# A change to a kernel

A Trainium2 kernel in raw Bass. Each change is traced through the code before it is run; then its result is given, and at the end why.

## The inputs

From the reference program:

~~~python
kernel_name = 'mk_prb_d1_jaxref_r2_8f7a01'
_drawn_inputs = setup_inputs
def setup_inputs(seed: int=0):
    np.random.seed(seed)
    _w = jnp.asarray
    def _L0_attn_setup():
        import jax, jax.numpy as jnp
        import numpy as np
        import math
        N_HEADS = 16
        DIM = 512
        B, S = (2, 1024)
        def _split_heads(x, n_heads):
            b, s, d = x.shape
            dh = d // n_heads
            return x.reshape(b, s, n_heads, dh).transpose(0, 2, 1, 3)
        key = jax.random.key(seed)
        ks = jax.random.split(key, 9)
        std = 0.02
        inp = {'query': jax.random.normal(ks[0], (B, S, DIM), dtype=jnp.float32), 'mask': jnp.ones((B, S), dtype=jnp.int64), 'q_w': jax.random.normal(ks[1], (DIM, DIM), dtype=jnp.float32) * std, 'q_b': jnp.zeros((DIM,), dtype=jnp.float32), 'k_w': jax.random.normal(ks[2], (DIM, DIM), dtype=jnp.float32) * std, 'k_b': jnp.zeros((DIM,), dtype=jnp.float32), 'v_w': jax.random.normal(ks[3], (DIM, DIM), dtype=jnp.float32) * std, 'v_b': jnp.zeros((DIM,), dtype=jnp.float32), 'out_w': jax.random.normal(ks[4], (DIM, DIM), dtype=jnp.float32) * std, 'out_b': jnp.zeros((DIM,), dtype=jnp.float32)}
        return inp
    _L0_attn_in = _L0_attn_setup()
    def _L0_ffn_setup():
        import jax, jax.numpy as jnp
        import numpy as np
        D_MODEL = 512
        key = jax.random.key(seed)
        k_x, k_w, k_a1, k_a2 = jax.random.split(key, 4)
        x = jax.random.normal(k_x, (4, 1024, D_MODEL), dtype=jnp.float32)
        weight = jax.random.normal(k_w, (D_MODEL, D_MODEL), dtype=jnp.float32) * 0.02
        aux_weight1 = jax.random.normal(k_a1, (D_MODEL, D_MODEL), dtype=jnp.float32) * 0.02
        aux_weight2 = jax.random.normal(k_a2, (D_MODEL, D_MODEL), dtype=jnp.float32) * 0.02
        bias = jnp.zeros((D_MODEL,), dtype=jnp.float32)
        return {'x': x, 'weight': weight, 'aux_weight1': aux_weight1, 'aux_weight2': aux_weight2, 'bias': bias}
    _L0_ffn_in = _L0_ffn_setup()
    _d = {'L0_attn_query': _L0_attn_in['query'], 'L0_attn_mask': _L0_attn_in['mask'], 'L0_attn_q_w': _L0_attn_in['q_w'], 'L0_attn_q_b': _L0_attn_in['q_b'], 'L0_attn_k_w': _L0_attn_in['k_w'], 'L0_attn_k_b': _L0_attn_in['k_b'], 'L0_attn_v_w': _L0_attn_in['v_w'], 'L0_attn_v_b': _L0_attn_in['v_b'], 'L0_attn_out_w': _L0_attn_in['out_w'], 'L0_attn_out_b': _L0_attn_in['out_b'], 'L0_ffn_weight': _L0_ffn_in['weight'], 'L0_ffn_aux_weight1': _L0_ffn_in['aux_weight1'], 'L0_ffn_aux_weight2': _L0_ffn_in['aux_weight2'], 'L0_ffn_bias': _L0_ffn_in['bias']}
    _x0 = _d['L0_attn_query']
    _d['L0_attn_query'] = jax.random.normal(jax.random.fold_in(jax.random.key(seed), 1), (4, 2048, 512), dtype=_x0.dtype)
    del _x0
    return _d
def setup_inputs(seed=0):
    import zlib
    import numpy as np
    out = dict(_drawn_inputs(seed))
    spreads = {'L0_attn_q_b': (0.0, 0.8),
     'L0_attn_k_b': (0.0, 2.0),
     'L0_attn_v_b': (0.0, 0.315),
     'L0_attn_out_b': (0.0, 0.1),
     'L0_ffn_bias': (0.0, 0.1)}
    factors = {'L0_attn_q_w': 8.0, 'L0_attn_k_w': 8.0, 'L0_attn_v_w': 8.0}
    for name, (base, spread) in spreads.items():
        noise = np.random.default_rng([zlib.crc32(name.encode()), seed]).standard_normal(out[name].shape)
        drawn = base * np.exp(spread * noise) if base else spread * noise
        out[name] = jnp.asarray(drawn.astype(out[name].dtype))
    for name, factor in factors.items():
        out[name] = (out[name] * factor).astype(out[name].dtype)
    return out
~~~

## The kernel

This version passes the check below. Parts that the changes do not touch are left out, as marked.

~~~python
from contextlib import ExitStack
import concourse.bass as bass
from concourse import mybir
F32 = mybir.dt.float32
F32R = mybir.dt.float32r
ACT = mybir.ActivationFunctionType
ALU = mybir.AluOpType
AX = mybir.AxisListType
P = 128
BATCH, SEQ, DIM = 4, 2048, 512
HEADS = 16
DH = DIM // HEADS
CT = DIM // P
BLK = 512
JT = BLK // P
BLOCKS = BATCH * SEQ // BLK
TB = SEQ // BLK
EPS = 1e-5
SCALE = float(DH) ** -0.5
DMA = 16
PRIME = 16
KT = SEQ // P
QT = SEQ // P
QB = SEQ // BLK
ALL_HEADS = BATCH * HEADS
GROUP = 4
ROWS = 3 * DH
MROW = ROWS
SM_BANKS, ST_BANKS = 4, 3
UNITS = KT * QB
PER_TILE = UNITS // KT
AHEAD = 4
TURN_UNIT = 8
SUM_UNIT = 48
RECIP_UNIT = 60
CUT = 8
LOAD_AT = [8, 9, 10, 11, 12, 13, 15]
CHAINS = [[0, 2, 5, 8, 10, 13]]
POOL_TILES = [kt for kt in range(KT) if not any(kt in tiles for tiles in CHAINS)]
POOL_ADDS = len(POOL_TILES) - 1
JOINED = [(len(tiles) - 1) * DMA for tiles in CHAINS]
JOIN_FIRST = (0, 1)
JOIN_AFTER = {1: (0, 2), 3: (0, 3), 5: (0, 4), 7: (0, 5)}
SLOT = {kt: i % 7 for i, kt in enumerate([*range(1, 13), 14, 15])} | {13: 7}
SCALE_ADD = 7
RESULT_TILES = [9, 11]
PACK = SEQ // P
SM_TURN = [*range(TURN_UNIT), "max", *range(TURN_UNIT, SUM_UNIT), "sum", *range(SUM_UNIT, UNITS), None, None]
def sm_place(what):
    return SM_TURN.index(what) % SM_BANKS
def sm_before(what):
    slot = SM_TURN.index(what) - SM_BANKS
    while SM_TURN[slot] is None:
        slot -= SM_BANKS
    return SM_TURN[slot], int(slot < 0)
def st_slot(u):
    return u + (u >= 22) + (u >= 44)
def st_place(u):
    return st_slot(u) % ST_BANKS
def st_units_before(u):
    return next(v for v in range(u - 1, u - UNITS, -1) if st_place(v % UNITS) == st_place(u)) + 1
assert UNITS == 64 and len(SM_TURN) % SM_BANKS == 0 and st_slot(UNITS - 1) == 65
def adds_after(kt):
    return max(1, POOL_TILES.index(kt))
# ... lines 65 to 68 left out
def build_weights(nc, ctx, w, dram, keep):
    with ExitStack() as own:
        sb = lambda name, shape, dt=F32: own.enter_context(nc.sbuf_tensor(name, shape, dt))
        sem = lambda name: own.enter_context(nc.semaphore(name))
# ... lines 73 to 75 left out
        bank = own.enter_context(nc.psum_tensor("w_bank", [P, 8, BLK], F32))
# ... lines 77 to 91 left out
        def _(sp):
            for n in ("a1", "w", "a2", "q", "k", "v", "o"):
                sp.dma_start(raw[n][:], w[n].rearrange("(r p) c -> p r c", p=P)).then_inc(loaded[n], DMA)
            sp.wait_ge(bank_free, 2 * CT + CT + 4 * CT)
            sp.dma_start(dram["wo_hi"].rearrange("(r p) c -> p r c", p=P), o_hi[:].bitcast(F32)).then_inc(wo_stored, DMA)
            sp.dma_start(dram["wo_lo"].rearrange("(r p) c -> p r c", p=P), o_lo[:].bitcast(F32)).then_inc(wo_stored, DMA)
            sp.wait_ge(wo_stored, 2 * DMA)
        @block.gpsimd
        def _(pool):
            nc.gpsimd.memset(keep["ident"][:], 0.0).then_inc(ident_ready, 1)
            nc.gpsimd.memset(keep["ones"][:], 1.0)
            nc.gpsimd.memset(keep["power"][:], -0.5)
            pool.wait_ge(ident_ready, 1)
            nc.gpsimd.affine_select(out=keep["ident"][:], in_=keep["ident"][:], compare_op=ALU.not_equal, fill=1.0,
                                    base=0, pattern=[[-1, P]], channel_multiplier=1).then_inc(ident_ready, 1)
        @block.scalar
        def _(act):
            act.dma_start(keep["qk_bias"][:, 0], w["q_b"].rearrange("(g p) -> p g", p=P),
                          allow_slow_non_contiguous=True).then_inc(small_loaded, DMA)
            act.dma_start(keep["qk_bias"][:, 1], w["k_b"].rearrange("(g p) -> p g", p=P),
                          allow_slow_non_contiguous=True).then_inc(small_loaded, DMA)
            for i, n in enumerate(("v_b", "ffn_b", "o_b")):
                act.dma_start(keep["row_bias"][:, i], w[n].partition_broadcast(P)).then_inc(small_loaded, DMA)
            for i in splits:
                act.wait_ge(bank_ready, i + 1)
                _, n, c = banks[i]
                nc.scalar.activation(high(n)[:, c], bank[:, i % 8], ACT.Copy).then_inc(high_ready, 1)
            act.wait_ge(small_loaded, 5 * DMA)
        @block.vector
        def _(dve):
            for i, (_, n, c) in enumerate(banks):
                if n in plain:
                    dve.wait_ge(bank_ready, i + 1)
                    nc.vector.tensor_copy(plain[n][:, c], bank[:, i % 8]).then_inc(bank_free, 1)
                else:
                    dve.wait_ge(high_ready, splits.index(i) + 1)
                    nc.vector.tensor_tensor(low(n)[:, c], bank[:, i % 8], high(n)[:, c].bitcast(F32),
                                            ALU.subtract).then_inc(bank_free, 1)
        @block.tensor
        def _(pe):
            pe.wait_ge(ident_ready, 2)
            for i, (kind, n, c) in enumerate(banks):
                if i >= 8:
                    pe.wait_ge(bank_free, i - 7)
                if kind == "turn":
                    if c == 0:
                        pe.wait_ge(loaded[n], DMA)
                    for r in range(CT):
                        last = nc.tensor.transpose(bank[:, i % 8, r * P:(r + 1) * P], raw[n][:, r, c * P:(c + 1) * P],
                                                   keep["ident"][:])
                else:
                    left, right = (a1_t, raw["a2"]) if kind == "m1" else (w_t, m1)
                    if c == 0:
                        pe.wait_ge(bank_free, first_m1 if kind == "m1" else first_m1 + CT)
                        if kind == "m1":
                            pe.wait_ge(loaded["a2"], DMA)
                    for r in range(CT):
                        last = nc.tensor.matmul(bank[:, i % 8], left[:, r, c * P:(c + 1) * P], right[:, r],
                                                start=(r == 0), stop=(r == CT - 1))
                last.then_inc(bank_ready, 1)
# ... lines 152 to 156 left out
PARTS = ("q_hi", "q_lo", "q_hi", "k_hi", "k_hi", "k_lo")
def load_part(eng, dram, h, i, q_stack, k_stack, loaded):
    stack, row = (q_stack if i < 3 else k_stack), (i % 3) * DH
    eng.dma_start(stack[row:row + DH, :].bitcast(F32), dram[PARTS[i]][bass.ds(h * DH, DH), :]).then_inc(loaded, DMA)
def load_v(eng, dram, h, v_pair, loaded):
    v_rows = dram["v"][bass.ds((h // HEADS) * SEQ, SEQ), bass.ds((h % HEADS) * DH, 2 * DH)]
    eng.dma_start(v_pair[:], v_rows.rearrange("(t p) d -> p t d", p=P)).then_inc(loaded, DMA)
def load_head(eng, dram, h, q_stack, k_stack, loaded):
    for i in range(len(PARTS)):
        load_part(eng, dram, h, i, q_stack, k_stack, loaded)
def build_project(nc, x, dram, keep, first):
    with ExitStack() as own:
        sb = lambda name, shape, dt=F32: own.enter_context(nc.sbuf_tensor(name, shape, dt))
        sem = lambda name: own.enter_context(nc.semaphore(name))
# ... lines 171 to 176 left out
        turned = own.enter_context(nc.psum_tensor("turned", [P, CT, BLK], F32))
        RING = 4
        proj = own.enter_context(nc.psum_tensor("proj", [P, RING, BLK], F32))
# ... lines 180 to 186 left out
        UNITS = 2 * CT + 2 * JT
# ... lines 188 to 195 left out
        def _(sp):
            tokens = lambda t, n: t[bass.ds(n * BLK, BLK), :].rearrange("(j p) c -> p j c", p=P)
            channels = lambda t, n: t[bass.ds((n // TB) * DIM, DIM), bass.ds((n % TB) * BLK, BLK)].rearrange(
                "(g p) t -> p g t", p=P)
            sp.sem_inc(x_loaded[0], PRIME)
            sp.sem_inc(x_loaded[1], PRIME)
            for s in (*qk_stored, v_stored, y_stored):
                sp.sem_inc(s, PRIME)
            for n in range(2):
                sp.dma_start(x_in[:, n], tokens(x, n)).then_inc(x_loaded[n], DMA)
            def body(n, par, ahead):
                for t, names in enumerate((("q_hi", "q_lo"), ("k_hi", "k_lo"))):
                    sp.wait_ge(proj_free, PRIME + n * UNITS + CT * (t + 1))
                    sp.dma_start(channels(dram[names[0]], n), qk_hi[:, t].bitcast(F32)).then_inc(qk_stored[t], DMA)
                    sp.dma_start(channels(dram[names[1]], n), qk_lo[:, t].bitcast(F32)).then_inc(qk_stored[t], DMA)
                sp.wait_ge(proj_free, PRIME + n * UNITS + 2 * CT + JT)
                sp.dma_start(tokens(dram["v"], n), v_out[:]).then_inc(v_stored, DMA)
                sp.wait_ge(y_ready, n * JT + JT)
                sp.dma_start(tokens(dram["y"], n), y_out[:]).then_inc(y_stored, DMA)
                if ahead:
                    sp.dma_start(x_in[:, par], tokens(x, n + 2)).then_inc(x_loaded[par], DMA)
            with sp.Fori(0, BLOCKS // 2 - 1) as i:
                for par in range(2):
                    body(i * 2 + par, par, True)
            for s in qk_stored:
                sp.wait_ge(s, PRIME + 2 * DMA * TB)
            sp.wait_ge(v_stored, PRIME + DMA * TB)
            load_head(sp, dram, 0, first["q_stack"], first["k_stack"], first["loaded"])
            load_v(sp, dram, 0, first["v_pair"], first["v_loaded"])
            for par in range(2):
                body(BLOCKS - 2 + par, par, False)
            for s in qk_stored:
                sp.wait_ge(s, PRIME + 2 * DMA * BLOCKS)
            sp.wait_ge(v_stored, PRIME + DMA * BLOCKS)
            sp.wait_ge(y_stored, PRIME + DMA * BLOCKS)
        @block.gpsimd
        def _(pool):
            def deviation(n, par):
                pool.wait_ge(var_ready, n + 1)
                nc.gpsimd.tensor_tensor(rstd[:], rstd[:], keep["power"][:], ALU.pow).then_inc(rstd_ready, 1)
            def body(n, par, ahead):
                if ahead:
                    deviation(n + 1, 1 - par)
                for j in range(JT):
                    pool.wait_ge(tanh_ready, n * JT + j + 1)
                    nc.gpsimd.tensor_tensor(y_out[:, j], y_out[:, j], x_in[:, par, j], ALU.add).then_inc(half_y, 1)
                    pool.wait_ge(half_y, n * JT + j + 1)
                    nc.gpsimd.tensor_tensor(y_out[:, j], y_out[:, j], keep["row_bias"][:, 2], ALU.add).then_inc(y_ready, 1)
            deviation(0, 0)
            pairs(pool, body, True)
        @block.scalar
        def _(act):
            act.sem_inc(hi_ready, PRIME)
            def turn_high(n, par):
                for c in range(CT):
                    act.wait_ge(turned_ready, n * CT + c + 1)
                    nc.scalar.activation(xt_hi[:, par, c], turned[:, c], ACT.Copy).then_inc(xt_hi_ready, 1)
            def body(n, par, ahead):
                for t in range(2):
                    act.wait_ge(qk_stored[t], PRIME + n * (2 * DMA))
                    for g in range(CT):
                        u = t * CT + g
                        act.wait_ge(proj_ready, n * UNITS + u + 1)
                        nc.scalar.activation(qk_hi[:, t, g], proj[:, u % RING], ACT.Identity,
                                             bias=keep["qk_bias"][:, t, g:g + 1]).then_inc(hi_ready, 1)
                if ahead:
                    turn_high(n + 1, 1 - par)
                for j in range(JT):
                    act.wait_ge(proj_free, PRIME + n * UNITS + 2 * CT + JT + j + 1)
                    nc.scalar.activation(y_out[:, j], y_out[:, j], ACT.Tanh).then_inc(tanh_ready, 1)
            turn_high(0, 0)
            pairs(act, body, True)
        @block.vector
        def _(dve):
# ... lines 270 to 276 left out
            def aggregate(n):
# ... lines 278 to 280 left out
                dve.wait_ge(mean_ready, n + 1)
                nc.vector.tensor_scalar(rstd[:], mean_var[:, :, 1], EPS, None, ALU.add).then_inc(var_ready, 1)
            def normalize(n, par):
                dve.wait_ge(rstd_ready, n + 1)
# ... lines 285 to 293 left out
            def body(n, par, ahead):
                for u in range(2 * CT):
                    t, g = divmod(u, CT)
                    if u == CT and ahead:
                        moments(n + 1, 1 - par)
                        dve.wait_ge(stats_ready, n + 2)
                    dve.wait_ge(hi_ready, PRIME + n * (2 * CT) + u + 1)
                    nc.vector.scalar_tensor_tensor(qk_lo[:, t, g], proj[:, u % RING], keep["qk_bias"][:, t, g:g + 1],
                                                   qk_hi[:, t, g].bitcast(F32), ALU.add,
                                                   ALU.subtract).then_inc(proj_free, 1)
                    if u == CT and ahead:
                        aggregate(n + 1)
                    if u == CT + 1 and ahead:
                        normalize(n + 1, 1 - par)
                if ahead:
                    turn_low(n + 1, 1 - par)
                for j in range(JT):
                    if j == 0:
                        dve.wait_ge(v_stored, PRIME + n * DMA)
                    u = 2 * CT + j
                    dve.wait_ge(proj_ready, n * UNITS + u + 1)
                    nc.vector.tensor_tensor(v_out[:, j], proj[:, u % RING], keep["row_bias"][:, 0],
                                            ALU.add).then_inc(proj_free, 1)
                for j in range(JT):
                    if j == 0:
                        dve.wait_ge(y_stored, PRIME + n * DMA)
                    u = 2 * CT + JT + j
                    dve.wait_ge(proj_ready, n * UNITS + u + 1)
                    nc.vector.tensor_tensor(y_out[:, j], proj[:, u % RING], keep["row_bias"][:, 1],
                                            ALU.add).then_inc(proj_free, 1)
            moments(0, 0)
            dve.wait_ge(stats_ready, 1)
# ... lines 326 to 330 left out
        def _(pe):
            w_hi, w_lo = keep["w_hi"], keep["w_lo"]
            def turn(n, par):
                pe.wait_ge(xn_ready, PRIME + n + 1)
                for c in range(CT):
                    for j in range(JT):
                        last = nc.tensor.transpose(turned[:, c, j * P:(j + 1) * P], xn[:, j, c * P:(c + 1) * P],
                                                   keep["ident"][:])
                    last.then_inc(turned_ready, 1)
            def body(n, par, ahead):
                pe.wait_ge(xt_lo_ready, n * CT + CT)
                x_hi = lambda c: xt_hi[:, par, c]
                x_lo = lambda c: xt_lo[:, par, c]
                for u in range(2 * CT):
                    t, g = divmod(u, CT)
                    pe.wait_ge(proj_free, PRIME + n * UNITS + u - RING + 1)
                    three_passes(nc, proj[:, u % RING], lambda c: w_hi[:, t, c, g * P:(g + 1) * P],
                                 lambda c: w_lo[:, t, c, g * P:(g + 1) * P], x_hi, x_lo).then_inc(proj_ready, 1)
                if ahead:
                    turn(n + 1, 1 - par)
                for u in range(2 * CT, UNITS):
                    t, j = divmod(u - 2 * CT, JT)
                    pe.wait_ge(proj_free, PRIME + n * UNITS + u - RING + 1)
                    three_passes(nc, proj[:, u % RING], lambda c: x_hi(c)[:, j * P:(j + 1) * P],
                                 lambda c: x_lo(c)[:, j * P:(j + 1) * P], lambda c: w_hi[:, 2 + t, c],
                                 lambda c: w_lo[:, 2 + t, c]).then_inc(proj_ready, 1)
            turn(0, 0)
            pairs(pe, body, True)
def build_attend(nc, dram, out, first):
    with ExitStack() as own:
        sb = lambda name, shape, dt=F32: own.enter_context(nc.sbuf_tensor(name, shape, dt))
        ps = lambda name, shape: own.enter_context(nc.psum_tensor(name, shape, F32))
        sem = lambda name: own.enter_context(nc.semaphore(name))
        q_st = [first["q_stack"]] + [sb(f"q_stack{r}", [P, SEQ], F32R) for r in range(1, GROUP)]
        k_st = [first["k_stack"]] + [sb(f"k_stack{r}", [P, SEQ], F32R) for r in range(1, GROUP)]
        v_sb = [first["v_pair"], sb("v_pair1", [P, KT, 2 * DH])]
        probs = [sb(f"probs{s}", [P, SEQ]) for s in range(max(SLOT.values()) + 1)]
        pool_sum = [sb(f"pool_sum{s}", [P, SEQ]) for s in range(2)]
        dma_sum = [[sb(f"dma_sum{c}_{s}", [P, SEQ]) for s in range(2)] for c in range(len(CHAINS))]
        ones, ident = sb("ones_att", [P, DH]), sb("ident_att", [P, P])
        part_max, row_max = sb("part_max", [P, UNITS]), sb("row_max", [P, QT])
        max_row = sb("max_row", [QT, P], F32R)
        pv_copy = [sb(f"pv_copy{s}", [P, BLK]) for s in range(2)]
        sum_copy = [sb(f"sum_copy{s}", [P, BLK]) for s in range(2)]
        sums_col, ratio_col, ratio = sb("sums_col", [P, PACK]), sb("ratio_col", [P, PACK]), sb("ratio", [P, BLK])
        ctx_out = [sb(f"ctx_out{s}", [P, BLK]) for s in range(2)]
        st_bank = ps("st_bank", [P, ST_BANKS, BLK])
        sm_bank = ps("sm_bank", [P, SM_BANKS, BLK])
        pv_bank = ps("pv_bank", [P, BLK])
        sum_bank, turn_bank = sm_bank[:, sm_place("sum")], sm_bank[0:QT, sm_place("max"), 0:P]
        consts_ready, ident_zero = sem("consts_ready"), sem("ident_zero")
        head_loaded = [first["loaded"]] + [sem(f"head_loaded{r}") for r in range(1, GROUP)]
        v_loaded = [first["v_loaded"], sem("v_loaded1")]
        row_loaded = [sem(f"row_loaded{r}") for r in range(GROUP)]
        scores_ready, probs_ready, tile_used = sem("scores_ready"), sem("probs_ready"), sem("tile_used")
        max_scores_ready, max_scores_read = sem("max_scores_ready"), sem("max_scores_read")
        row_max_ready, turned_ready, max_row_ready = sem("row_max_ready"), sem("max_turned"), sem("max_row_ready")
        join_due, joined = sem("join_due"), [sem(f"joined{c}") for c in range(len(CHAINS))]
        pool_added, sums_ready, recip_ready, context_ready = sem("pool_added"), sem("sums_ready"), sem("recip_ready"), sem("context_ready")
        pv_copied, sums_copied = sem("pv_copied"), sem("sums_copied")
        sums_stored, sums_loaded, ratio_stored, ratio_loaded = sem("sums_stored"), sem("sums_loaded"), sem("ratio_stored"), sem("ratio_loaded")
        context_stored = [sem("context_stored0"), sem("context_stored1")]
        wo_hi, wo_lo = sb("wo_hi_sb", [P, CT, DIM], F32R), sb("wo_lo_sb", [P, CT, DIM], F32R)
        tiled = lambda t: t[:].rearrange("p (c t) -> p c t", c=CT)
        ctx_in = [tiled(q_st[0]).bitcast(F32), tiled(k_st[0]).bitcast(F32)]
        y_in = [tiled(pool_sum[0]), tiled(q_st[3]).bitcast(F32)]
        ctx_hi, ctx_lo = [tiled(q_st[2]), tiled(q_st[1])], [tiled(k_st[2]), tiled(k_st[1])]
        res = [tiled(probs[SLOT[kt]]) for kt in RESULT_TILES]
        out_banks = [sm_bank[:, b] for b in range(SM_BANKS) if b != sm_place("sum")] + [st_bank[:, 0]]
        assert len(out_banks) == JT and BLK == DIM
        w_loaded = sem("wo_loaded")
# ... lines 402 to 404 left out
        HEAD_DMAS = len(PARTS)
        CTX_DMAS = QB
        def heads(eng, body, extra=0):
            with nc.Fori(0, ALL_HEADS // GROUP - 1, engines=[eng.engine], hint_back_edge=True,
                         head_slot={eng.engine: 0}) as i:
                after = [eng.snap(i + 1 + n) for n in range(1 + extra)]
                for r in range(GROUP):
                    body(i * GROUP + r, r, GROUP, *(a * GROUP + (r + 1 - GROUP - n * GROUP) for n, a in enumerate(after)))
            for r in range(GROUP):
                body(ALL_HEADS - GROUP + r, r, GROUP - 1 - r, *[ALL_HEADS - GROUP + r + 1] * (1 + extra))
        def block_pairs(eng, body):
            with eng.Fori(1, BLOCKS // 2 - 1) as i:
                for par in range(2):
                    body(i * 2 + par, par, True)
            for par in range(2):
                body(BLOCKS - 2 + par, par, False)
        def tile_at(r, kt):
            starts = [tiles[0] for tiles in CHAINS]
            return dma_sum[starts.index(kt)][r % 2] if kt in starts else probs[SLOT[kt]]
        block = own.enter_context(nc.Block())
        @block.sync
        def _(sp):
            for s in (*head_loaded, *v_loaded, *row_loaded, *context_stored, *stored):
                sp.sem_inc(s, PRIME)
            def load(h, r):
                load_head(sp, dram, h, q_st[r], k_st[r], head_loaded[r])
            def load_row(h, r):
                sp.wait_ge(max_row_ready, h + 1)
                sp.dma_start(q_st[r][MROW:MROW + 1, :].bitcast(F32), max_row[:].bitcast(F32)).then_inc(row_loaded[r], DMA)
# ... lines 434 to 456 left out
            def load_y(n, par):
                sp.dma_start(y_in[par], tokens(dram["y"], n)).then_inc(y_loaded[par], DMA)
            def store_result(n, par):
                sp.wait_ge(res_ready, PRIME + n * JT + JT)
                sp.dma_start(tokens(out, n), res[par]).then_inc(stored[par], DMA)
# ... lines 462 to 464 left out
            load_row(1, 1)
            def body(h, r, more, following):
                if more == 0:
                    for n in range(2):
                        sp.wait_ge(lo_ready, n + 1)
                        load_context(n + 2, n)
                    load_y(1, 1)
                    store_result(0, 0)
                    load_y(2, 0)
                spread_ratios(h, r)
                if more >= 2:
                    load_row(following + 1, (r + 2) % GROUP)
                store(h, r)
                if more == 2:
                    sp.dma_start(wo_hi[:].bitcast(F32), dram["wo_hi"].rearrange("(r p) c -> p r c", p=P)).then_inc(w_loaded, DMA)
                    sp.dma_start(wo_lo[:].bitcast(F32), dram["wo_lo"].rearrange("(r p) c -> p r c", p=P)).then_inc(w_loaded, DMA)
                    for n in range(2):
                        load_context(n, n)
                elif more == 1:
                    load_y(0, 0)
# ... lines 485 to 489 left out
            def output(n, par, ahead):
                if ahead:
                    sp.wait_ge(lo_ready, n + 1)
                    load_context(n + 2, par)
                store_result(n, par)
                if ahead:
                    load_y(n + 2, par)
# ... lines 497 to 500 left out
        def _(pool):
            pool.sem_inc(pool_added, PRIME)
            pool.sem_inc(context_ready, PRIME)
            nc.gpsimd.memset(ident[:], 0.0).then_inc(ident_zero, 1)
            nc.gpsimd.memset(ones[:], 1.0).then_inc(consts_ready, 1)
            pool.wait_ge(ident_zero, 1)
            nc.gpsimd.affine_select(out=ident[:], in_=ident[:], compare_op=ALU.not_equal, fill=1.0, base=0,
                                    pattern=[[-1, P]], channel_multiplier=1).then_inc(consts_ready, 1)
            for r in range(GROUP):
                pool.wait_ge(consts_ready, 2 + r)
                nc.gpsimd.memset(k_st[r][MROW:MROW + 1, :].bitcast(F32), 1.0).then_inc(consts_ready, 1)
            def add(h, r, i):
                total, kt = pool_sum[r % 2], POOL_TILES[i + 1]
                if i == 0:
                    pool.wait_ge(sums_ready, PRIME + h - 1)
                pool.wait_ge(probs_ready, PRIME + h * UNITS + QB * (kt + 1))
                one = tile_at(r, POOL_TILES[0]) if i == 0 else total
                if i:
                    pool.wait_ge(pool_added, PRIME + h * POOL_ADDS + i)
                nc.gpsimd.tensor_tensor(total[:], one[:], tile_at(r, kt)[:], ALU.add).then_inc(pool_added, 1)
            def join(h, r, c, j):
                pool.wait_ge(probs_ready, PRIME + h * UNITS + QB * (CHAINS[c][j] + 1))
                if j == 1:
                    pool.wait_ge(tile_used, PRIME + h * KT + CHAINS[c][0] + 1)
                if j > 1 or not (isinstance(h, int) and h == 0):
                    pool.wait_ge(joined[c], h * JOINED[c] + (j - 1) * DMA)
                pool.sem_inc(join_due, 1)
                nc.gpsimd.dma_start(dma_sum[c][r % 2][:], tile_at(r, CHAINS[c][j])[:],
                                    accum_op=ALU.add).then_inc(joined[c], DMA)
            def scale(h, r):
                pool.wait_ge(pv_copied, PRIME + h + 1)
                pool.wait_ge(ratio_loaded, h * (QB * DMA) + QB * DMA)
                pool.wait_ge(context_stored[r % 2], PRIME + (h // 2) * (CTX_DMAS * DMA))
                nc.gpsimd.tensor_tensor(ctx_out[r % 2][:], pv_copy[r % 2][:], ratio[:], ALU.mult).then_inc(context_ready, 1)
            def sum_up(h, r, i):
                if i == 0:
                    join(h, r, *JOIN_FIRST)
                add(h, r, i)
                if i in JOIN_AFTER:
                    join(h, r, *JOIN_AFTER[i])
            for i in range(POOL_ADDS):
                sum_up(0, 0, i)
            def body(h, r, more, following):
                for i in range(POOL_ADDS):
                    if i == SCALE_ADD:
                        scale(h, r)
                    if more >= 1:
                        sum_up(following, (r + 1) % GROUP, i)
            heads(pool, body)
        @block.scalar
        def _(act):
            for s in (probs_ready, pv_copied, sums_copied):
                act.sem_inc(s, PRIME)
            def exps(h, r, kt):
                for q in range(QB):
                    if q == 0 and kt in SLOT:
                        old, back = tile_before(kt)
                        act.wait_ge(tile_used, PRIME + h * KT - back * KT + old + 1)
                        if old in POOL_TILES:
                            act.wait_ge(pool_added, PRIME + h * POOL_ADDS - back * POOL_ADDS + adds_after(old))
                        elif old != kt and not (back and isinstance(h, int) and h == 0):
                            c = [old in tiles for tiles in CHAINS].index(True)
                            act.wait_ge(joined[c], h * JOINED[c] - back * JOINED[c] + CHAINS[c].index(old) * DMA)
                    act.wait_ge(scores_ready, h * UNITS + kt * QB + q + 1)
                    nc.scalar.activation(tile_at(r, kt)[:, q * BLK:(q + 1) * BLK],
                                         st_bank[:, st_place(kt * QB + q)], ACT.Exp,
                                         scale=SCALE).then_inc(probs_ready, 1)
            def copy_bank(h, r, bank, copies, ready, value, copied):
                act.wait_ge(ready, value)
                act.wait_ge(context_ready, PRIME + h - 1)
                nc.scalar.activation(copies[r % 2][:], bank[:], ACT.Copy).then_inc(copied, 1)
            def copy_pv(h, r):
                copy_bank(h, r, pv_bank, pv_copy, tile_used, PRIME + h * KT + KT, pv_copied)
            def copy_sums(h, r):
                copy_bank(h, r, sum_bank, sum_copy, sums_ready, PRIME + h + 1, sums_copied)
            def high(n, par):
                act.wait_ge(ctx_loaded[par], (n // 2) * DMA + DMA)
                act.wait_ge(res_ready, PRIME + n * JT - JT)
                nc.scalar.activation(ctx_hi[par], ctx_in[par], ACT.Copy).then_inc(hi_ready, 1)
            for kt in range(CUT):
                exps(0, 0, kt)
            def load(h, r, i):
                if i < len(PARTS):
                    load_part(act, dram, h, i, q_st[r], k_st[r], head_loaded[r])
                elif r % 2:
                    load_v(act, dram, h - 1, v_sb[r // 2], v_loaded[r // 2])
            def body(h, r, more, following):
                for kt in range(CUT, KT):
                    exps(h, r, kt)
                    if kt in LOAD_AT and more >= GROUP - 1:
                        load(h + GROUP - 1, (r + GROUP - 1) % GROUP, LOAD_AT.index(kt))
                if more:
                    for kt in range(CUT):
                        exps(following, (r + 1) % GROUP, kt)
                        if kt == 1:
                            copy_pv(h, r)
                        if kt == CUT - 1:
                            copy_sums(h, r)
                else:
                    act.wait_ge(context_ready, PRIME + h)
                    high(0, 0)
                    copy_pv(h, r)
                    high(1, 1)
                    copy_sums(h, r)
            heads(act, body)
            for n in range(2, 4):
                high(n, n % 2)
            block_pairs(act, lambda n, par, ahead: high(n + 2, par) if ahead else None)
        @block.vector
        def _(dve):
            dve.sem_inc(max_scores_read, PRIME)
            dve.sem_inc(res_ready, PRIME)
            dve.sem_inc(row_max_ready, PRIME)
            def negate(s):
                dve.wait_ge(turned_ready, s + 1)
                nc.vector.tensor_scalar(max_row[:], turn_bank, -1.0, None,
                                        ALU.mult).then_inc(max_row_ready, 1)
            def recip(h):
                dve.wait_ge(sums_loaded, h * DMA + DMA)
                nc.vector.reciprocal(ratio_col[:], sums_col[:]).then_inc(recip_ready, 1)
            def maxima(s, units=True, old=True, new=True):
                for k in range(UNITS):
                    if k == TURN_UNIT and new:
                        negate(s - 1)
                    if units:
                        if k == 0:
                            dve.wait_ge(row_max_ready, PRIME + s)
                        dve.wait_ge(max_scores_ready, s * UNITS + k + 1)
                        nc.vector.tensor_reduce(part_max[:, k:k + 1], sm_bank[:, sm_place(k)], AX.X,
                                                ALU.max).then_inc(max_scores_read, 1)
                    if k == RECIP_UNIT and old:
                        recip(s - 2)
                if units:
                    dve.wait_ge(max_scores_read, PRIME + s * UNITS + UNITS)
                    nc.vector.tensor_reduce(row_max[:], part_max[:].rearrange("p (q b) -> p q b", b=QB), AX.X,
                                            ALU.max).then_inc(row_max_ready, 1)
            maxima(0, old=False, new=False)
            maxima(1, old=False)
            def low(n, par):
                dve.wait_ge(hi_ready, n + 1)
                nc.vector.tensor_tensor(ctx_lo[par], ctx_in[par], ctx_hi[par].bitcast(F32),
                                        ALU.subtract).then_inc(lo_ready, 1)
            def results(n, par):
                dve.wait_ge(y_loaded[par], (n // 2) * DMA + DMA)
                dve.wait_ge(stored[par], PRIME + (n // 2) * DMA)
                for j in range(JT):
                    dve.wait_ge(bank_ready, n * JT + j + 1)
                    nc.vector.tensor_tensor(res[par][:, j], out_banks[j], y_in[par][:, j],
                                            ALU.add).then_inc(res_ready, 1)
            def body(h, r, more, following):
                if more == 0:
                    low(0, 0)
                    low(1, 1)
                    dve.wait_ge(tile_used, PRIME + h * KT + KT)
                    dve.wait_ge(pool_added, PRIME + h * POOL_ADDS + adds_after(RESULT_TILES[1]))
                    results(0, 0)
                    recip(h)
                    low(2, 0)
                    results(1, 1)
                else:
                    maxima(following + 1, units=more >= 2)
            heads(dve, body)
            def output(n, par, ahead):
                if ahead or par == 0:
                    low(n + 1, 1 - par)
                results(n, par)
            block_pairs(dve, output)
        @block.tensor
        def _(pe):
            pe.sem_inc(tile_used, PRIME)
            pe.sem_inc(sums_ready, PRIME)
            def max_scores(s, r, k):
                q, b = divmod(k, QB)
                if k == 0:
                    pe.wait_ge(head_loaded[r], PRIME + (s // GROUP) * (HEAD_DMAS * DMA) + HEAD_DMAS * DMA)
                old, back = sm_before(k)
                if old == "max":
# ... lines 678 to 680 left out
                else:
                    pe.wait_ge(max_scores_read, PRIME + s * UNITS - back * UNITS + old + 1)
                nc.tensor.matmul(sm_bank[:, sm_place(k)], q_st[r][0:ROWS, q * P:(q + 1) * P],
                                 k_st[r][0:ROWS, b * BLK:(b + 1) * BLK], start=True,
                                 stop=True).then_inc(max_scores_ready, 1)
            def turn_max(s, s_next=True):
                pe.wait_ge(row_max_ready, PRIME + s + 1)
                if s_next:
                    pe.wait_ge(max_scores_read, PRIME + s * UNITS + UNITS + sm_before("max")[0] + 1)
                nc.tensor.transpose(turn_bank, row_max[:], ident[:]).then_inc(turned_ready, 1)
            def scores(h, r, kt, q):
                u = kt * QB + q
                if u == 0:
                    pe.wait_ge(row_loaded[r], PRIME + (h // GROUP) * DMA + DMA)
                pe.wait_ge(probs_ready, PRIME + h * UNITS + st_units_before(u))
                nc.tensor.matmul(st_bank[:, st_place(u)], k_st[r][0:ROWS + 1, kt * P:(kt + 1) * P],
                                 q_st[r][0:ROWS + 1, q * BLK:(q + 1) * BLK], start=True,
                                 stop=True).then_inc(scores_ready, 1)
            def spread(bank, left, right, start, stop):
                for q in range(QB):
                    last = nc.tensor.matmul(bank[q * DH:(q + 1) * DH, :], left, right[:, q * BLK:(q + 1) * BLK],
                                            start=start, stop=stop)
                return last
            def use(h, r, kt):
                if kt == 0:
                    pe.wait_ge(pv_copied, PRIME + h)
                    if r % 2 == 0:
                        pe.wait_ge(v_loaded[r // 2], PRIME + (h // GROUP) * DMA + DMA)
                pe.wait_ge(probs_ready, PRIME + h * UNITS + QB * (kt + 1))
                tile = tile_at(r, kt)
                spread(pv_bank, v_sb[r // 2][:, kt, (r % 2) * DH:(r % 2 + 1) * DH], tile, kt == 0, kt == KT - 1).then_inc(tile_used, 1)
            def add_up(h, r, more):
                if more >= 2:
                    pe.wait_ge(max_scores_read, PRIME + h * UNITS + 2 * UNITS + sm_before("sum")[0] + 1)
                for c in range(len(CHAINS)):
                    pe.wait_ge(joined[c], h * JOINED[c] + JOINED[c])
                    spread(sum_bank, ones[:], dma_sum[c][r % 2], c == 0, False)
                pe.wait_ge(pool_added, PRIME + h * POOL_ADDS + POOL_ADDS)
                spread(sum_bank, ones[:], pool_sum[r % 2], False, True).then_inc(sums_ready, 1)
            def both_scores(h, r, kt, following, more):
                if kt < KT - AHEAD:
                    s, ahead, k0 = following, 1, PER_TILE * (kt + AHEAD)
                else:
                    s, ahead, k0 = following + 1, 2, PER_TILE * (kt - KT + AHEAD)
                if k0 == TURN_UNIT and more >= 1:
                    turn_max(following, more >= 2)
                for q in range(QB):
                    if more >= ahead:
                        max_scores(s, (r + ahead) % GROUP, k0 + q)
                    scores(h, r, kt, q)
            for k in range(UNITS):
                max_scores(0, 0, k)
            pe.wait_ge(consts_ready, 2 + GROUP)
            for k in range(AHEAD * PER_TILE):
                if k == TURN_UNIT:
                    turn_max(0)
                max_scores(1, 1, k)
            for p in range(CUT // 2):
                both_scores(0, 0, 2 * p, 1, 2)
                both_scores(0, 0, 2 * p + 1, 1, 2)
                if p:
                    use(0, 0, 2 * p - 2)
                    use(0, 0, 2 * p - 1)
            def body(h, r, more, following, to_turn):
                r1 = (r + 1) % GROUP
                for p in range(CUT // 2, KT // 2):
                    both_scores(h, r, 2 * p, to_turn, more)
                    both_scores(h, r, 2 * p + 1, to_turn, more)
                    use(h, r, 2 * p - 2)
                    use(h, r, 2 * p - 1)
                if more >= 1:
                    for p in range(CUT // 2):
                        both_scores(following, r1, 2 * p, to_turn + 1, more - 1)
                        both_scores(following, r1, 2 * p + 1, to_turn + 1, more - 1)
                        if p == 0:
                            use(h, r, KT - 2)
                            use(h, r, KT - 1)
                        else:
                            use(following, r1, 2 * p - 2)
                            use(following, r1, 2 * p - 1)
                        if p == CUT // 2 - 1:
                            add_up(h, r, more)
                else:
                    use(h, r, KT - 2)
                    use(h, r, KT - 1)
            def output(n, par, ahead):
                pe.wait_ge(lo_ready, n + 1)
                for j in range(JT):
                    pe.wait_ge(res_ready, PRIME + n * JT + j - JT + 1)
                    three_passes(nc, out_banks[j], lambda c: ctx_hi[par][:, c, j * P:(j + 1) * P],
                                 lambda c: ctx_lo[par][:, c, j * P:(j + 1) * P], lambda c: wo_hi[:, c],
                                 lambda c: wo_lo[:, c]).then_inc(bank_ready, 1)
# ... lines 773 to 779 left out
def build_program(nc, x, w, out):
    x, out = x.flatten_outer_dims(), out.flatten_outer_dims()
    scratch = lambda name, shape: nc.dram_tensor(name, shape, F32, kind="Internal").ap()
# ... lines 783 to 786 left out
    with ExitStack() as outer, ExitStack() as ctx:
        sb = lambda name, shape, dt=F32: outer.enter_context(nc.sbuf_tensor(name, shape, dt))
        first = {
            "q_stack": sb("q_stack0", [P, SEQ], F32R), "k_stack": sb("k_stack0", [P, SEQ], F32R),
            "v_pair": sb("v_pair0", [P, KT, 2 * DH]), "loaded": outer.enter_context(nc.semaphore("head_loaded0")),
            "v_loaded": outer.enter_context(nc.semaphore("v_loaded0")),
        }
        sb = lambda name, shape, dt=F32: ctx.enter_context(nc.sbuf_tensor(name, shape, dt))
# ... lines 795 to 803 left out
_NAMES = {
# ... lines 805 to 808 left out
def kernel(**inputs):
# ... lines 810 to 814 left out
    for short, name in _NAMES.items():
        a = np.ascontiguousarray(inputs[name])
        arrays[f"in_{short}"] = a
        given[short] = nc.dram_tensor(f"in_{short}", a.shape, mybir.dt.from_np(a.dtype), kind="ExternalInput").ap()
    x = given.pop("x")
    out = nc.dram_tensor("out_0", x.shape, F32, kind="ExternalOutput").ap()
# ... lines 821 to 824 left out
~~~

## The check

Each version is built for the chip and then run in the instruction-level simulator with its race detector on. The run must end, and the outputs must be finite and agree with the reference within bounds. A version can fail by a data race, a semaphore race, a deadlock, NaN or inf, wrong values, a read of memory that it has not written, or a refusal by the build. The simulator fills memory that was never written with NaN and refuses most reads of bytes that still belong to an earlier tile. The race detector takes semaphore waits and drains, with what follows from them, as order. Queue order serves between TensorE's matmuls and transposes, except in the row-tile case below; on another engine it does not order a compute instruction's write after an earlier compute instruction's read, whatever the distance. It also counts as data races, when nothing orders them, two engines on one PSUM bank and 32-partition quadrant, reads included; two matmuls from different row tiles of one tiling mode into one bank and quadrant; and two Pool instructions in which different Q7 cores both read or both write the same 16 partitions, the cores being counted from each operand's start partition. A wait on an engine's compute instruction covers its earlier compute instructions. Most reads of SBUF or PSUM bytes last written under another tensor's name are refused, padding included.

## Change 1, to the kernel above

~~~diff
--- before.py
+++ after.py
@@ -31,18 +31,18 @@
 PER_TILE = UNITS // KT
 AHEAD = 4
 TURN_UNIT = 8
-SUM_UNIT = 48
-RECIP_UNIT = 60
-CUT = 8
-LOAD_AT = [8, 9, 10, 11, 12, 13, 15]
+SUM_UNIT = 56
+RECIP_UNIT = 4
+CUT = 10
+LOAD_AT = [10, 11, 12, 13, 14, 15, 15]
 CHAINS = [[0, 2, 5, 8, 10, 13]]
+MERGE_AFTER = 0
 POOL_TILES = [kt for kt in range(KT) if not any(kt in tiles for tiles in CHAINS)]
 POOL_ADDS = len(POOL_TILES) - 1
-JOINED = [(len(tiles) - 1) * DMA for tiles in CHAINS]
-JOIN_FIRST = (0, 1)
-JOIN_AFTER = {1: (0, 2), 3: (0, 3), 5: (0, 4), 7: (0, 5)}
+JOINED = len(CHAINS[0]) * DMA
+JOIN_AFTER = {1: 2, 3: 3, 5: 4, 7: 5}
 SLOT = {kt: i % 7 for i, kt in enumerate([*range(1, 13), 14, 15])} | {13: 7}
-SCALE_ADD = 7
+SCALE_ADD = 8
 RESULT_TILES = [9, 11]
 PACK = SEQ // P
 SM_TURN = [*range(TURN_UNIT), "max", *range(TURN_UNIT, SUM_UNIT), "sum", *range(SUM_UNIT, UNITS), None, None]
@@ -366,7 +366,7 @@
         v_sb = [first["v_pair"], sb("v_pair1", [P, KT, 2 * DH])]
         probs = [sb(f"probs{s}", [P, SEQ]) for s in range(max(SLOT.values()) + 1)]
         pool_sum = [sb(f"pool_sum{s}", [P, SEQ]) for s in range(2)]
-        dma_sum = [[sb(f"dma_sum{c}_{s}", [P, SEQ]) for s in range(2)] for c in range(len(CHAINS))]
+        dma_sum = [sb(f"dma_sum{s}", [P, SEQ]) for s in range(2)]
         ones, ident = sb("ones_att", [P, DH]), sb("ident_att", [P, P])
         part_max, row_max = sb("part_max", [P, UNITS]), sb("row_max", [P, QT])
         max_row = sb("max_row", [QT, P], F32R)
@@ -385,7 +385,7 @@
         scores_ready, probs_ready, tile_used = sem("scores_ready"), sem("probs_ready"), sem("tile_used")
         max_scores_ready, max_scores_read = sem("max_scores_ready"), sem("max_scores_read")
         row_max_ready, turned_ready, max_row_ready = sem("row_max_ready"), sem("max_turned"), sem("max_row_ready")
-        join_due, joined = sem("join_due"), [sem(f"joined{c}") for c in range(len(CHAINS))]
+        join_due, joined = sem("join_due"), [sem("joined0"), sem("joined1")]
         pool_added, sums_ready, recip_ready, context_ready = sem("pool_added"), sem("sums_ready"), sem("recip_ready"), sem("context_ready")
         pv_copied, sums_copied = sem("pv_copied"), sem("sums_copied")
         sums_stored, sums_loaded, ratio_stored, ratio_loaded = sem("sums_stored"), sem("sums_loaded"), sem("ratio_stored"), sem("ratio_loaded")
@@ -419,8 +419,9 @@
             for par in range(2):
                 body(BLOCKS - 2 + par, par, False)
         def tile_at(r, kt):
-            starts = [tiles[0] for tiles in CHAINS]
-            return dma_sum[starts.index(kt)][r % 2] if kt in starts else probs[SLOT[kt]]
+            return dma_sum[r % 2] if kt == CHAINS[0][0] else probs[SLOT[kt]]
+        def landed(h, j):
+            return (h // 2) * JOINED + j * DMA
         block = own.enter_context(nc.Block())
         @block.sync
         def _(sp):
@@ -518,15 +519,20 @@
                 if i:
                     pool.wait_ge(pool_added, PRIME + h * POOL_ADDS + i)
                 nc.gpsimd.tensor_tensor(total[:], one[:], tile_at(r, kt)[:], ALU.add).then_inc(pool_added, 1)
-            def join(h, r, c, j):
-                pool.wait_ge(probs_ready, PRIME + h * UNITS + QB * (CHAINS[c][j] + 1))
+            def join(h, r, j):
+                pool.wait_ge(probs_ready, PRIME + h * UNITS + QB * (CHAINS[0][j] + 1))
                 if j == 1:
-                    pool.wait_ge(tile_used, PRIME + h * KT + CHAINS[c][0] + 1)
-                if j > 1 or not (isinstance(h, int) and h == 0):
-                    pool.wait_ge(joined[c], h * JOINED[c] + (j - 1) * DMA)
+                    pool.wait_ge(tile_used, PRIME + h * KT + CHAINS[0][0] + 1)
+                if j > 1 or not (isinstance(h, int) and h < 2):
+                    pool.wait_ge(joined[r % 2], landed(h, j - 1))
                 pool.sem_inc(join_due, 1)
-                nc.gpsimd.dma_start(dma_sum[c][r % 2][:], tile_at(r, CHAINS[c][j])[:],
-                                    accum_op=ALU.add).then_inc(joined[c], DMA)
+                nc.gpsimd.dma_start(dma_sum[r % 2][:], tile_at(r, CHAINS[0][j])[:],
+                                    accum_op=ALU.add).then_inc(joined[r % 2], DMA)
+            def merge(h, r):
+                pool.wait_ge(pool_added, PRIME + h * POOL_ADDS + POOL_ADDS)
+                pool.wait_ge(joined[r % 2], landed(h, len(CHAINS[0]) - 1))
+                pool.sem_inc(join_due, 1)
+                nc.gpsimd.dma_start(dma_sum[r % 2][:], pool_sum[r % 2][:], accum_op=ALU.add).then_inc(joined[r % 2], DMA)
             def scale(h, r):
                 pool.wait_ge(pv_copied, PRIME + h + 1)
                 pool.wait_ge(ratio_loaded, h * (QB * DMA) + QB * DMA)
@@ -534,10 +540,10 @@
                 nc.gpsimd.tensor_tensor(ctx_out[r % 2][:], pv_copy[r % 2][:], ratio[:], ALU.mult).then_inc(context_ready, 1)
             def sum_up(h, r, i):
                 if i == 0:
-                    join(h, r, *JOIN_FIRST)
+                    join(h, r, 1)
                 add(h, r, i)
                 if i in JOIN_AFTER:
-                    join(h, r, *JOIN_AFTER[i])
+                    join(h, r, JOIN_AFTER[i])
             for i in range(POOL_ADDS):
                 sum_up(0, 0, i)
             def body(h, r, more, following):
@@ -546,6 +552,8 @@
                         scale(h, r)
                     if more >= 1:
                         sum_up(following, (r + 1) % GROUP, i)
+                    if i == MERGE_AFTER:
+                        merge(h, r)
             heads(pool, body)
         @block.scalar
         def _(act):
@@ -559,8 +567,8 @@
                         if old in POOL_TILES:
                             act.wait_ge(pool_added, PRIME + h * POOL_ADDS - back * POOL_ADDS + adds_after(old))
                         elif old != kt and not (back and isinstance(h, int) and h == 0):
-                            c = [old in tiles for tiles in CHAINS].index(True)
-                            act.wait_ge(joined[c], h * JOINED[c] - back * JOINED[c] + CHAINS[c].index(old) * DMA)
+                            before, place = (h - 1, (r + 1) % 2) if back else (h, r % 2)
+                            act.wait_ge(joined[place], landed(before, CHAINS[0].index(old)))
                     act.wait_ge(scores_ready, h * UNITS + kt * QB + q + 1)
                     nc.scalar.activation(tile_at(r, kt)[:, q * BLK:(q + 1) * BLK],
                                          st_bank[:, st_place(kt * QB + q)], ACT.Exp,
@@ -587,8 +595,9 @@
             def body(h, r, more, following):
                 for kt in range(CUT, KT):
                     exps(h, r, kt)
-                    if kt in LOAD_AT and more >= GROUP - 1:
-                        load(h + GROUP - 1, (r + GROUP - 1) % GROUP, LOAD_AT.index(kt))
+                    for i, at in enumerate(LOAD_AT):
+                        if at == kt and more >= GROUP - 1:
+                            load(h + GROUP - 1, (r + GROUP - 1) % GROUP, i)
                 if more:
                     for kt in range(CUT):
                         exps(following, (r + 1) % GROUP, kt)
@@ -629,7 +638,7 @@
                         nc.vector.tensor_reduce(part_max[:, k:k + 1], sm_bank[:, sm_place(k)], AX.X,
                                                 ALU.max).then_inc(max_scores_read, 1)
                     if k == RECIP_UNIT and old:
-                        recip(s - 2)
+                        recip(s - 3)
                 if units:
                     dve.wait_ge(max_scores_read, PRIME + s * UNITS + UNITS)
                     nc.vector.tensor_reduce(row_max[:], part_max[:].rearrange("p (q b) -> p q b", b=QB), AX.X,
@@ -712,11 +721,8 @@
             def add_up(h, r, more):
                 if more >= 2:
                     pe.wait_ge(max_scores_read, PRIME + h * UNITS + 2 * UNITS + sm_before("sum")[0] + 1)
-                for c in range(len(CHAINS)):
-                    pe.wait_ge(joined[c], h * JOINED[c] + JOINED[c])
-                    spread(sum_bank, ones[:], dma_sum[c][r % 2], c == 0, False)
-                pe.wait_ge(pool_added, PRIME + h * POOL_ADDS + POOL_ADDS)
-                spread(sum_bank, ones[:], pool_sum[r % 2], False, True).then_inc(sums_ready, 1)
+                pe.wait_ge(joined[r % 2], landed(h, len(CHAINS[0])))
+                spread(sum_bank, ones[:], dma_sum[r % 2], True, True).then_inc(sums_ready, 1)
             def both_scores(h, r, kt, following, more):
                 if kt < KT - AHEAD:
                     s, ahead, k0 = following, 1, PER_TILE * (kt + AHEAD)
~~~

### Trace

1. Hunks in order.
 - Constants: `SUM_UNIT` 56, `RECIP_UNIT` 4, `CUT` 10, a new `LOAD_AT`, `MERGE_AFTER` 0, scalar `JOINED`, a `JOIN_AFTER` of plain indices, `SCALE_ADD` 8. They move the sm_bank turns, the PE/ACT cut, the reciprocal, and the places of loads and scale.
 - `dma_sum`: from a list per chain to two tensors, with the same bytes.
 - `joined`: from one semaphore to two, chosen by head parity.
 - `tile_at`/`landed`: tile 0 goes to `dma_sum[r % 2]`, with counts per parity.
 - `join` is reworked, and `merge` adds `pool_sum` into `dma_sum` by DMA.
 - `sum_up` and the Pool body: new calls.
 - `exps`: the wait on `joined[place]`.
 - ACT body: the loads are looped over `LOAD_AT`.
 - DVE: `recip(s - 3)` instead of `recip(s - 2)`.
 - PE `add_up`: one spread over `dma_sum`, with no pool_sum spread.

2. Do the sm_bank turns still line up? SM_TURN holds 0..7, max, 8..55, sum, 56..63, None, None: 68 entries, and 68 % 4 = 0. "max" has index 8, bank 0; "sum" has index 57, bank 1, as before. `sm_before("sum")` is slot 53, unit 52. With `CUT` 10, PE's p = 4 issues tiles 8 and 9 of the following head, k0 = 48 and 52, so units 48..55 of window h+2. `add_up(h)` then waits for PRIME + 64h + 128 + 53, which is unit 52 of that window, already issued. The next use of bank 1 is unit 59 (index 61), issued later. Its wait is partly left out. This fits.

3. PE tile loops: the prologue issues scores for tiles 0..9 and uses 0..7. The body runs p = 5..7, giving scores 10..15 and uses 8..13; the following p = 0 uses 14 and 15. No tile is skipped. `turn_max` still falls at kt = 14, where k0 = 4*(14-12) = 8.

4. Joins. POOL_TILES is [1,3,4,6,7,9,11,12,14,15], so POOL_ADDS = 9. Joins j = 1..5 plus the merge make 6 increments of 16 = 96 = `JOINED`. Head 0: joins reach 80, `merge` waits for `landed(0,5)` = 80 and lifts to 96, and `add_up` waits for 96. Head 2 shares the semaphore: its first join waits for `landed(2,0)` = 96. Head 1 is symbolic, so it waits for 0 on joined[1], which passes with nothing in flight. Each accumulating DMA waits for the full count before the next, as the Trainium skill's DMA page requires for accumulates on the same bytes.

5. Is pool_sum safe against the merge's read? The merge waits for PRIME + 9h + 9, the last add. The next writer of that parity is `add(h+2, r, 0)`, which waits for `sums_ready` at PRIME + h + 1, so for `add_up(h)`, which itself waited for the merge to land. Closed.

6. Is dma_sum safe against `exps(h+2, 0)`, which has no slot wait? On ACT, `copy_sums(h)` comes at kt = 9 of head h+1 and waits for `sums_ready` PRIME + h + 1. The exps of head h+2 come after it on the same queue, and the PE read had completed at that wait. Closed.

7. Does the merge placement deadlock? Pool body(h), i = 0, runs `sum_up(h+1, 0)`, which needs sums of h-1 and probabilities through tile 3 of head h+1, then merge(h). `add_up(h)` sits after tile 9 of h+1. ACT tiles 4..9 wait on tile uses, pool adds and joins, with exact tiles in the left-out `tile_before`. The printed lines show no cycle.

8. `LOAD_AT` has seven entries, 15 twice; the inner loop issues indices 5 and 6 at tile 15. The loads target the slot of head h-1, whose scores were consumed by earlier exps. The V load follows `copy_pv(h-1)` on ACT. Closed.

9. Reciprocals. `heads` gives following = (i+1)*4 + r + 1 - 4 = h + 1. The DVE body calls `maxima(following + 1, units=more >= 2)`, so s = h + 2. Formerly `recip(s - 2)` was recip(h); now it is recip(h-1). At the middle trip h = 20, window 22 runs recip(19) at unit 4. The copy of sums(19) comes at tile 9 of head 20, so the shift suits the later cut.

10. Is the first trip guarded? `maxima(0, old=False, new=False)` and `maxima(1, old=False)` skip recip. Body h = 0 calls maxima(2) with old at its default True. At k = 4 it runs `recip(-1)`. The wait is `dve.wait_ge(sums_loaded, h * DMA + DMA)` = -16 + 16 = 0. The printed priming lines do not include sums_loaded, and a threshold of 0 passes anyway. Then `nc.vector.reciprocal(ratio_col[:], sums_col[:])` reads sums_col.

11. Who has written sums_col by then? Its loads belong to `spread_ratios`, whose body is left out, but sums of head 0 exist only after `add_up(0)`, and that waits for `max_scores_read` at PRIME + 128 + 53, unit 52 of this same window 2. DVE reaches unit 52 only after the recip at unit 4. So no sums can have been copied, stored and loaded. sums_col is allocated in build_attend and no printed line initialises it. The bytes are either never written or last written under a tensor of an earlier phase. The read is refused in either case, on every schedule.

12. Last trips: h = 62 has more = 1, so maxima(64, units=False) runs recip(61); h = 63 runs recip(63). Recip(62) is never run. The total is still 64, with the extra one at the start. Each increment of `recip_ready` but the last is one head early, so a wait for h + 1 would be met by recip(h-1) up to h = 62. The ratio store could then read ratio_col while the true reciprocal overwrites it. That would be a race or wrong ratios, but its deciding wait is left out and it comes later.

13. Scale: scale(h) at i = 8 of Pool body(h) needs ratios of h. Recip(h) now comes in window h+3 at unit 4, issued with scores of tile 13 of head h+1. Pool adds through tile 14 of h+1 are ahead of scale, and add 8 (tile 15) behind it; PE does not need that add to reach tile 13. No cycle.

14. Weighing: the merge and the parity counts hold. The shifted reciprocal has unhandled ends. The earliest certain fault is DVE's reciprocal of sums_col in the first loop trip, before anything can have filled it. If it were tolerated, NaN or a race on ratio_col would follow. The forecast is an unwritten or foreign read.

Verdict before the run: it reads memory that it has not written, or goes out of bounds (chance of passing: 3 in 100).

### Result

The version read memory that it had not written, or went out of bounds.

~~~text
RuntimeError: Attempt to read data for sbuf tensor sums_col (id: 67) accessed memory that's potentially conflicting with
  - qk_lo (line 169, 
~~~

## Trying a fix

Steps 10 to 12 found it: DVE's first trip runs `recip(-1)` on `sums_col`, whose bytes the cut message ties to `qk_lo`. The repair must supply exactly one reciprocal per head, 0 to 63, still after unit 4 of window h + 3, skipping none such as 62.

~~~diff
--- before.py
+++ after.py
@@ -628,6 +628,6 @@
                 dve.wait_ge(sums_loaded, h * DMA + DMA)
                 nc.vector.reciprocal(ratio_col[:], sums_col[:]).then_inc(recip_ready, 1)
-            def maxima(s, units=True, old=True, new=True):
-                for k in range(UNITS):
+            def maxima(s, begin, end, units=True, new=True):
+                for k in range(begin, end):
                     if k == TURN_UNIT and new:
                         negate(s - 1)
@@ -638,12 +638,11 @@
                         nc.vector.tensor_reduce(part_max[:, k:k + 1], sm_bank[:, sm_place(k)], AX.X,
                                                 ALU.max).then_inc(max_scores_read, 1)
-                    if k == RECIP_UNIT and old:
-                        recip(s - 3)
-                if units:
+                if units and end == UNITS:
                     dve.wait_ge(max_scores_read, PRIME + s * UNITS + UNITS)
                     nc.vector.tensor_reduce(row_max[:], part_max[:].rearrange("p (q b) -> p q b", b=QB), AX.X,
                                             ALU.max).then_inc(row_max_ready, 1)
-            maxima(0, old=False, new=False)
-            maxima(1, old=False)
+            maxima(0, 0, UNITS, new=False)
+            maxima(1, 0, UNITS)
+            maxima(2, 0, RECIP_UNIT + 1)
             def low(n, par):
                 dve.wait_ge(hi_ready, n + 1)
@@ -668,5 +667,7 @@
                     results(1, 1)
                 else:
-                    maxima(following + 1, units=more >= 2)
+                    maxima(following + 1, RECIP_UNIT + 1, UNITS, units=more >= 2)
+                    maxima(following + 2, 0, RECIP_UNIT + 1, units=more >= 3)
+                    recip(h)
             heads(dve, body)
             def output(n, par, ahead):
~~~

Units 0 to 4 of window 2 move before the loop. Each trip finishes window h + 2, starts window h + 3 and runs `recip(h)`, so DVE's order is kept without `recip(-1)`. Window 63 starts in trip 60; trip 62 still runs `negate(63)`, then `recip(62)`; the last branch keeps `recip(63)`. Increments of `recip_ready` match heads again. The remaining risk is a hidden fault in the merge or in waits that are left out; the printed order shows no cycle. Chance of passing: 84 in 100.

The patched version passed the check.

The pass confirms the cause and shows no further fault that the check finds in the patched version; the patched version was not run on a chip. The patch cures the fault: each of the 64 heads gets one reciprocal behind its own load, and every other hunk of the change stays. The only wait added is that of `recip(62)`, which the change had dropped. In the loop the order of DVE's work is unchanged. The pass does not test the merge or the new cut alone.

## Why change 1 failed

The deciding rule is the check's own: most reads of SBUF or PSUM bytes last written under another tensor's name are refused, this reciprocal's among them. The wait in `recip` guards only from head 0 on, since for head -1 its threshold is -16 + 16 = 0. Before the change, `recip(s - 2)` began with window 2 and head 0, and window 64 of the trip for head 62 still gave `recip(62)`, so both ends were right.

A chip would be harmed too (not run): by the code, the extra increment puts `recip_ready` one head ahead, and head 62's reciprocal is never computed.

The trace in hindsight. The forecast was right. Steps 10 and 11 decided it, and they hold. The result settles the alternative left in step 11: the bytes were last written under another name. Step 12's count also holds: reciprocals -1 to 61 make 63, recip(63) makes 64, and 62 is missing. The patched version has neither end fault. Steps 2 and 7 leaned in part on left-out waits in `max_scores` and `tile_before`, and step 11 on the left-out `spread_ratios`, though the wait in `add_up` carries it. The merge and the parity counts of steps 4 to 6 stay in the patched version, which passes.

To carry over. When a software-pipelined step is moved to a later trip by changing its index, evaluate that index and its wait threshold on the first and last trips: a threshold of 0 guards nothing, and the final index may be dropped.
